# Two-layer attention stack with channel mixing and a gated recurrence

A Trainium2 kernel in raw Bass, and a series of changes to it. Each change is traced through the code, then its result is given.

The kernel runs 16 sequences through attention, a channel-mixing block, a second causal attention with a linear position bias, and a gated recurrence. Each of five engines walks the same software pipeline: a turn has two slots of 32 beats, and `STEPS` lists the work of each beat with an offset to its sequence. PE writes scores into `SC` and `MX`, value products into `AV` and all other products into the three banks of `DN`, taken within the turns in the fixed rotation of `ORDER`. ACT computes exponentials into `P`, DVE takes row maxima and normalizes, Pool does small elementwise work, and SP moves data through DRAM. Semaphores with a fixed count per sequence, awaited through `t.need`, order the hand-overs within the turns.

## The inputs

The reference program's inputs, by name, type and shape:

~~~text
L0_attn_x: float32 [16, 512, 256]
L0_attn_Wq: float32 [256, 256]
L0_attn_bq: float32 [256]
L0_attn_Wk: float32 [256, 256]
L0_attn_bk: float32 [256]
L0_attn_Wv: float32 [256, 256]
L0_attn_bv: float32 [256]
L0_attn_Wo: float32 [256, 256]
L0_attn_bo: float32 [256]
L0_ffn_W_r: float32 [256, 256]
L0_ffn_W_k: float32 [256, 256]
L0_ffn_W_v: float32 [256, 256]
L0_ffn_mu_r: float32 [256]
L0_ffn_mu_k: float32 [256]
L1_attn_q_w: float32 [256, 256]
L1_attn_k_w: float32 [256, 256]
L1_attn_v_w: float32 [256, 256]
L1_attn_o_w: float32 [256, 256]
L1_ffn_wf: float32 [256, 256]
L1_ffn_uf: float32 [256, 256]
L1_ffn_bf: float32 [256]
L1_ffn_wi: float32 [256, 256]
L1_ffn_ui: float32 [256, 256]
L1_ffn_bi: float32 [256]
L1_ffn_wc: float32 [256, 256]
L1_ffn_uc: float32 [256, 256]
L1_ffn_bc: float32 [256]
L1_ffn_wo: float32 [256, 256]
L1_ffn_uo: float32 [256, 256]
L1_ffn_bo: float32 [256]
L1_ffn_in_c: float32 [256]
~~~

## The kernel

This version passes the check below. Parts that the changes do not touch are left out, as marked.

~~~python
import concourse.bass as bass
from concourse import mybir
from contextlib import ExitStack
TERM = 16
Q_TERMS = (0, 1, 2, 0, 1, 0)
K_TERMS = (0, 0, 0, 1, 1, 2)
ROW_EXTRA = 6 * TERM
ROWS_ALIBI = 6
ROW_MAX = ROW_EXTRA + ROWS_ALIBI
ROWS = ROW_MAX + 2
W_NAMES = ("q0", "k0", "v0", "o0", "fr", "fk", "fv", "q1", "k1", "v1", "o1",
           "wf", "uf", "wi", "ui", "wc", "uc", "wo", "uo")
COL_NAMES = ("bq", "bk", "mu_r", "mu_k", "bf", "bi", "bc", "in_c")
ROW_NAMES = ("bv", "bo", "bo_rnn")
BEATS = 32
HALF_MAX = 20
LOOP_START = 2
B_TOTAL = 16
DENSE_BANKS = 3
LAST_BUFFERS = 4
def _steps():
    table = [[[] for _ in range(BEATS)] for _ in (0, 1)]
    def put(slot, beat, kind, layer, off, index=0):
        table[slot][beat].append((kind, layer, off, index))
    for slot in (0, 1):
        e_layer, e_off, m_layer, m_off = SLOTS[slot]
        p_layer, p_off, pm_layer, pm_off = SLOTS[1 - slot]
        before = 0 if slot else -1
        put(slot, 2, "back", p_layer, p_off + before, 3)
        for g in range(3):
            put(slot, 8 * g + 11, "back", e_layer, e_off, g)
        put(slot, 0, "maxT", pm_layer, pm_off + before, 1)
        put(slot, HALF_MAX, "maxT", m_layer, m_off, 0)
    put(0, 2, "norm1", 0, 1)
    put(0, 3, "unit1", 0, 1)
    for k in (0, 1):
        put(0, k, "v", 1, -1, k)
        put(0, 3 + k, "onT", 1, -2, k)
        put(0, 5 + k, "proj", 1, -2, k)
        put(0, 6 + k, "nT1", 0, 1, k)
        put(0, 10 + k, "nT4", 1, -2, k)
        put(0, 25 + 2 * k, "zo", 1, -2, k)
    put(0, 6, "norm4", 1, -2)
    put(0, 7, "unit4", 1, -2)
    for k, beat in enumerate((8, 9, 17, 18)):
        put(0, beat, "qk", 0, 1, k)
        put(0, beat + 2, "mid", 0, 1, k)
    for k, beat in enumerate((11, 13, 15, 19, 21, 23)):
        put(0, beat, "gates", 1, -2, k)
        put(0, beat + 1, "gates_end", 1, -2, k)
    put(0, 24, "recur", 1, -2, 0)
    put(0, 25, "recur", 1, -2, 1)
    for k in (0, 1):
        put(1, 3 + k, "onT", 0, 0, k)
        put(1, 5 + k, "proj", 0, 0, k)
        put(1, 8 + 4 * k, "v", 0, 1, k)
        put(1, 10 + k, "nT2", 0, 0, k)
        put(1, 14 + k, "fk", 0, 0, k)
        put(1, 16 + k, "fr", 0, 0, k)
        put(1, 18 + k, "fv", 0, 0, k)
        put(1, 23 + k, "nT3", 0, 0, k)
# ... lines 62 to 67 left out
    for k in range(4):
        put(1, 25 + k, "qk", 1, 0, k)
        put(1, 27 + k, "mid", 1, 0, k)
    return table
SLOTS = ((0, 0, 1, -1), (1, -1, 0, 1))
BANKED = ("v", "onT", "proj", "nT1", "nT2", "nT3", "nT4", "gates", "zo", "qk", "fk", "fr", "fv", "back", "maxT")
STEPS = _steps()
ORDER = [s for slot in STEPS for beat in slot for s in beat if s[0] in BANKED]
PLACE = {s: n for n, s in enumerate(ORDER)}
assert len(PLACE) == len(ORDER)
IN_TURN = -(-len(ORDER) // DENSE_BANKS) * DENSE_BANKS
ORDER += [None] * (IN_TURN - len(ORDER))
OTHER_EXP = (-2, 1)
OTHER_MAX = (-2, 1)
MAX_COUNTS = (
    (0, 0, 0, 0, 0, 0, 1, 0, 1, 1, 1, 1, 2, 1, 2, 2, 2, 1, 2, 1, 2, 1, 2, 1, 2, 1, 0, 1, 1, 1, 1, 1),
    (1, 1, 1, 1, 1, 1, 1, 0, 0, 1, 1, 1, 0, 0, 1, 2, 2, 2, 1, 0, 0, 1, 0, 1, 1, 2, 2, 2, 2, 1, 1, 1))
assert all(len(c) == BEATS and sum(c) == 32 and sum(c[:HALF_MAX]) >= 16 for c in MAX_COUNTS)
def max_units(slot, beat):
    edge = sum(MAX_COUNTS[slot][:beat])
    units = range(edge, edge + MAX_COUNTS[slot][beat])
    return units[:1], units[1:]
PER_SEQ = dict(x_in=16, res_in=16, bias_added=1, x2_stored=16, x2_in=16, x3_stored=16, zo_stored=16,
               shifted_a=4, shifted=4, square=2, ffn_out=2, keep=1, new=1, state=1)
for _n in "1234":
    PER_SEQ.update({"stats" + _n: 4, "moments" + _n: 4, "eps" + _n: 1, "rstd" + _n: 1, "normed" + _n: 4,
                    f"nT{_n}_full": 2, f"nT{_n}_out": 2})
for _l in "01":
    PER_SEQ.update({k + _l: n for k, n in dict(
        v_full=2, v_out=2, onT_full=2, onT_out=2, proj_full=2, proj_out=2, qk_full=4, qk_high=4, qk_out=4,
        qk_mid=4, qk_low=4, back_full=4, recip=4, back_out=4, maxT_full=2, maxT_out=2, max_high=2, max_low=2,
        av_full=16, av_out=4,
        q_stored=16, k_stored=16, stack_lo=144, stack_hi=144, rows_lo=32, rows_hi=32).items()})
for _l in "01":
    for _b in "ab":
        PER_SEQ.update({k + _b + _l: 32 for k in ("max_full", "max_out", "score_full", "exp_out")})
PER_SEQ.update(gates_full1=6, gates_out1=6, zo_full1=2, zo_out1=2, fk_full0=2, fk_out0=2, fr_full0=2, fr_out0=2,
               fv_full0=2, fv_out0=2)
def freed_by(step):
    kind, layer, _, index = step
    name = kind + "_out" if kind[0] == "n" else f"{kind}_out{layer}"
    signals = [(name, index + 1)]
    if kind == "nT2":
        signals.append(("shifted_a", 2 * index + 2))
    return signals
def sequence_stack_kernel(nc, x, weights, columns, rows, ident_f, ident_b, causal, extra_q, extra_k, out):
    fp32, bf16 = mybir.dt.float32, mybir.dt.bfloat16
    ALU, ACT = mybir.AluOpType, mybir.ActivationFunctionType
    AX_X = mybir.AxisListType.X
    B, S, D = x.shape
    assert B == B_TOTAL
    H, HD = 16, 16
    V_HEAD = HD + 1
    V_ROW = V_HEAD * (H - 1) + 32
    NT = S // 128
    NC = D // 128
    EPS = 1e-5
    SCALE = float(HD) ** -0.5
    parts_dram = [[nc.dram_tensor(f"parts_{n}{layer}", (3, NC * 128, S), bf16, kind="Internal").ap() for n in "qk"]
                  for layer in (0, 1)]
    x2_dram = nc.dram_tensor("x_after_layer0", (B, S, D), fp32, kind="Internal").ap()
    x3_dram = nc.dram_tensor("x_after_attention1", (B, S, D), fp32, kind="Internal").ap()
    zo_dram = nc.dram_tensor("output_gate_input", (B, S, D), fp32, kind="Internal").ap()
    ctx = ExitStack()
    with ctx:
        def sb(name, shape, dt=fp32):
            return ctx.enter_context(nc.sbuf_tensor(name, shape, dt))
        W = sb("W", [128, len(W_NAMES), NC, D])
# ... lines 136 to 139 left out
        idf = sb("idf", [128, 128])
        idb = sb("idb", [128, 128], bf16)
        msk = sb("msk", [128, 128], bf16)
        zero_col = sb("zero_col", [128, 1])
        x_sb = sb("x_sb", [128, NT, D])
# ... lines 145 to 161 left out
        V = [sb(f"V{n}", [128, NT, V_ROW]) for n in (0, 1)]
# ... lines 163 to 165 left out
        P = sb("P", [128, 2, 4, S])
# ... lines 167 to 172 left out
        SC = ctx.enter_context(nc.psum_tensor("SC", [128, 2, S], fp32))
        MX = ctx.enter_context(nc.psum_tensor("MX", [128, 2, S], fp32))
        AV = ctx.enter_context(nc.psum_tensor("AV", [128, S], fp32))
        DN = ctx.enter_context(nc.psum_tensor("DN", [128, DENSE_BANKS, S], fp32))
        sem = {n: ctx.enter_context(nc.semaphore(n)) for n in PER_SEQ}
        for n in ("consts_in", "memsets", "halves", "state_set", "cu_full", "cu_out",
                  "zsum", "ztanh", "zfinal",
                  *(f"z_{n}{p}" for n in ("in", "stored") for p in range(LAST_BUFFERS))):
            sem[n] = ctx.enter_context(nc.semaphore(n))
        def w(name):
            return W[:, W_NAMES.index(name), :, :]
        def c_(name, c):
            i = COL_NAMES.index(name)
            return col[:, i, c:c + 1]
        credited = ("state", "x3_stored", *(f"z_stored{p}" for p in range(LAST_BUFFERS)))
        class Turn:
            def __init__(self, eng):
                self.eng, self.n, self.i = eng, {}, None
            def done(self, ins, name, by=1):
                self.n[name] = self.n.get(name, 0) + by
                ins.then_inc(sem[name], by)
            def need(self, name, off, n):
                value = self.i * PER_SEQ[name] + (off * PER_SEQ[name] + n + (name in credited))
                if isinstance(value, int):
                    value = min(value, B * PER_SEQ[name] + (name in credited))
                else:
                    assert (LOOP_START + off) * PER_SEQ[name] + n + (name in credited) > 0, name
                if not isinstance(value, int) or value > 0:
                    self.eng.wait_ge(sem[name], value)
            def has(self, off):
                return not isinstance(self.i, int) or 0 <= self.i + off < B
            def steps(self, slot, beat):
                for step in STEPS[slot][beat]:
                    if self.has(step[2]):
                        yield step
            def run(self, body):
                for i in range(-1, LOOP_START):
                    self.i = i
                    body()
                self.n = {}
                with self.eng.Fori(LOOP_START, B - 1) as i:
                    self.i = i
                    body()
                for name, n in self.n.items():
                    assert n == PER_SEQ[name], (name, n, PER_SEQ[name])
                for i in (B - 1, B, B + 1):
                    self.i = i
                    body()
        def bank(step):
            return DN[:, PLACE[step] % DENSE_BANKS, :]
        def heads_of_V(layer, k):
            tiles = V[layer][:, 2 * k:2 * k + 2, 0:V_HEAD * H]
            return tiles.rearrange("p t (h d) -> p t h d", d=V_HEAD)[:, :, :, 0:HD]
        def token_tiles(ap):
            return ap.rearrange("p (t d) -> p t d", d=D)
        def dram(ap, i):
            if isinstance(i, int):
                return ap[i].rearrange("(t p) d -> p t d", p=128)
            return ap[bass.ds(i, 1)].rearrange("o (t p) d -> p (o t) d", p=128)
        def gate_in(p):
            return Ks[0][:].rearrange("p h n -> p (h n)").bitcast(fp32)[:, p * NT * D:(p + 1) * NT * D]
        def x_last(p):
            return Qs[0][:].rearrange("p h n -> p (h n)").bitcast(fp32)[:, p * NT * D:(p + 1) * NT * D]
        block = ctx.enter_context(nc.Block())
        @block.sync
        def _(sp):
            for dst, src in ((W[:], weights.rearrange("w (c p) n -> p w c n", p=128)),
# ... lines 240 to 242 left out
                             (Ks[0][ROW_EXTRA:ROWS], extra_k), (Ks[1][ROW_EXTRA:ROWS], extra_k)):
                sp.dma_start(dst, src).then_inc(sem["consts_in"], 16)
            for r in range(len(ROW_NAMES)):
                sp.dma_start(row[:, r, :], rows[r:r + 1, :].partition_broadcast(128)).then_inc(sem["consts_in"], 16)
            t = Turn(sp)
            where = {}
            def at(off):
                return where[off]
            def store_parts(layer, off, sides=(0, 1)):
                for side in sides:
                    t.need(f"qk_low{layer}", off, 2 * side + 2)
                    t.done(sp.dma_start(parts_dram[layer][side].rearrange("t (c p) n -> p t c n", p=128),
                                        parts[:, side]), "qk"[side] + f"_stored{layer}", 16)
            def load_stack(layer, off, hi):
                if hi:
                    for b in "ab":
                        t.need(f"score_full{b}{layer}", off - 1, 32)
                else:
                    t.need(f"q_stored{layer}", off, 16)
                    t.need(f"k_stored{layer}", off, 16)
                heads = slice(8 * hi, 8 * hi + 8)
                for side in (0, 1):
                    src = parts_dram[layer][side]
                    dst = (Qs, Ks)[side][layer]
                    runs = ([(k, p, 1) for k, p in enumerate(K_TERMS)] if side
                            else [(0, 0, 3), (3, 0, 2), (5, 0, 1)])
                    for k, p, m in runs:
                        t.done(sp.dma_start(dst[TERM * k:TERM * (k + m), heads],
                                            src[p:p + m].rearrange("t (d h) n -> (t d) h n", h=H)[:, heads]),
                               ("stack_lo", "stack_hi")[hi] + str(layer), 16)
            def load_max_rows(layer, off, hi):
                t.need(f"maxT_out{layer}", off, hi + 1)
                for part in (0, 1):
                    t.done(sp.dma_start(Qs[layer][ROW_MAX + part:ROW_MAX + part + 1, 8 * hi:8 * hi + 8],
                                        mT[8 * part:8 * part + 8, :]), ("rows_lo", "rows_hi")[hi] + str(layer), 16)
            def slot0():
                if t.has(0):
                    load_max_rows(0, 0, 1)
                if t.has(-1):
                    load_stack(1, -1, 1)
                if t.has(0):
                    t.need("x2_stored", -1, 16)
                    t.done(sp.dma_start(xres[0][:], dram(x, at(0))), "res_in", 16)
                if t.has(1):
                    store_parts(0, 1, (0,))
                if t.has(-1):
                    load_max_rows(1, -1, 0)
                if t.has(-2):
                    t.need("proj_out1", -2, 2)
                    t.done(sp.dma_start(dram(x3_dram, at(-2)), xres[1][:]), "x3_stored", 16)
                if t.has(1):
                    store_parts(0, 1, (1,))
                    load_stack(0, 1, 0)
                if t.has(-2):
                    t.need("zo_out1", -2, 2)
                    t.done(sp.dma_start(dram(zo_dram, at(-2)), gate_r[:]), "zo_stored", 16)
            def slot1():
                if t.has(-1):
                    load_max_rows(1, -1, 1)
                if t.has(1):
                    load_stack(0, 1, 1)
                    load_max_rows(0, 1, 0)
                if t.has(-1):
                    t.need("x3_stored", -2, 16)
                    t.done(sp.dma_start(xres[1][:], dram(x2_dram, at(-1))), "x2_in", 16)
                if t.has(0):
                    t.need("normed3", 0, 4)
                    t.done(sp.dma_start(dram(x2_dram, at(0)), xres[0][:]), "x2_stored", 16)
                    store_parts(1, 0)
                    load_stack(1, 0, 0)
            def turn():
                for off in (-2, -1, 0):
                    where[off] = t.i + off if isinstance(t.i, int) else sp.snap(t.i + off)
                slot0()
                slot1()
            t.run(turn)
            for b in "ab":
                sp.wait_ge(sem[f"score_full{b}0"], 32 * B)
                sp.wait_ge(sem[f"max_full{b}0"], 32 * B)
            sp.wait_ge(sem["x3_stored"], 16 * B + 1)
            sp.wait_ge(sem["zo_stored"], 16 * B)
            with sp.Fori(0, B // LAST_BUFFERS) as i:
                numbers = [sp.snap(LAST_BUFFERS * i + p) for p in range(LAST_BUFFERS)]
                for p, n in enumerate(numbers):
                    sp.wait_ge(sem[f"z_stored{p}"], 16 * i + 1)
                    sp.dma_start(token_tiles(gate_in(p)), dram(zo_dram, n)).then_inc(sem[f"z_in{p}"], 16)
                    sp.dma_start(token_tiles(x_last(p)), dram(x3_dram, n)).then_inc(sem[f"z_in{p}"], 16)
            for p in range(LAST_BUFFERS):
                sp.wait_ge(sem[f"z_stored{p}"], 16 * (B // LAST_BUFFERS) + 1)
        @block.gpsimd
        def _(pool):
            pool.wait_ge(sem["memsets"], N_MEMSETS)
            pool.wait_ge(sem["consts_in"], CONSTS)
            t = Turn(pool)
            def step(kind, layer, off, k):
                if kind[:4] == "norm":
                    n = kind[4]
                    t.need("moments" + n, off, 4)
                    t.done(pool.tensor_tensor(var_eps[:], mom[:, :, 1], eps[:], ALU.add), "eps" + n)
                    t.need("eps" + n, off, 1)
                    t.done(pool.tensor_tensor(rstd[:], var_eps[:], minus_half[:], ALU.pow), "rstd" + n)
                elif kind == "mid":
                    side, c = k // 2, k % 2
                    t.need(f"qk_mid{layer}", off, k + 1)
                    if k == 3:
                        for b in "ab":
                            t.need(f"score_full{b}{layer}", off - 1, 16)
                    t.done(pool.tensor_tensor(parts[:, side, 2, c, :], rest[:, k % 2, :], parts[:, side, 1, c, :],
                                              ALU.subtract), f"qk_low{layer}")
                elif kind == "fk":
                    t.need("fk_out0", off, k + 1)
                    t.done(pool.tensor_tensor(act2[:, k, :], act2[:, k, :], act2[:, k, :], ALU.mult), "square")
            def turn():
                for slot in (0, 1):
                    for beat in range(BEATS):
                        if slot == 0 and beat == 20 and t.has(0):
                            t.need("res_in", 0, 16)
                            for tt in range(NT):
                                ins = pool.tensor_tensor(xres[0][:, tt, :], xres[0][:, tt, :], row[:, 1, :], ALU.add)
                            t.done(ins, "bias_added")
                        for s in t.steps(slot, beat):
                            step(*s)
            t.run(turn)
            pool.wait_ge(sem["cu_out"], 2)
            with pool.Fori(0, B // LAST_BUFFERS) as i:
                for p in range(LAST_BUFFERS):
                    pool.wait_ge(sem[f"z_in{p}"], 32 * i + 32)
                    pool.tensor_tensor(gate_in(p), gate_in(p), h_sb[:].rearrange("p t d -> p (t d)"), ALU.add)\
                        .then_inc(sem["zsum"], 1)
        @block.scalar
        def _(act):
# ... lines 374 to 377 left out
            def exp_unit(layer, off, u):
                g, kt, pair = u // 8, u // 2 % 4, u % 2
                if u >= 4 and pair == 0:
                    t.need(f"av_full{layer}", off, u // 2 - 1)
                elif pair == 0:
                    t.need(f"av_full{1 - layer}", off + OTHER_EXP[layer], 15 + u // 2)
                n = queries(layer, kt)
                for a in (0, 1):
                    t.need(f"score_full{'ab'[a]}{layer}", off, u + 1)
                    t.done(act.activation(P[:, kt % 2, 2 * pair + a, 0:n], SC[:, a, 0:n], ACT.Exp, scale=SCALE),
                           f"exp_out{'ab'[a]}{layer}")
            def unload(layer, off, g):
                if g:
                    t.need(f"back_full{layer}", off, g)
                else:
                    t.need(f"back_full{1 - layer}", off + OTHER_EXP[layer], 4)
                t.need(f"av_full{layer}", off, 4 * g + 4)
                t.done(act.activation(oT[:], AV[:], ACT.Copy), f"av_out{layer}")
            def step(kind, layer, off, k):
                o = bank((kind, layer, off, k)) if kind in BANKED else None
                both = slice(2 * k, 2 * k + 2)
                if kind in ("onT", "nT1", "nT2", "nT3", "nT4"):
                    tag = str(layer) if kind == "onT" else ""
                    t.need(kind + "_full" + tag, off, k + 1)
                    dst = hN[:, k, :] if kind in ("nT1", "nT3") else hT[:, k, 1:S + 1]
                    t.done(act.activation(dst, o, ACT.Copy), kind + "_out" + tag)
                    if kind == "nT2":
                        for m in (1, 0):
                            t.done(act.activation(mix[:, m, k, :], o, ACT.Copy, scale=c_(("mu_r", "mu_k")[m], k)),
                                   "shifted_a")
                elif kind == "qk":
                    side, c = k // 2, k % 2
                    t.need(f"qk_full{layer}", off, k + 1)
                    bias = c_(("bq", "bk")[side], c) if layer == 0 else zero_col[:]
                    t.done(act.activation(parts[:, side, 0, c, :], o, ACT.Identity, bias=bias), f"qk_high{layer}")
                elif kind == "maxT":
                    t.need(f"maxT_full{layer}", off, k + 1)
                    t.done(act.activation(mT[:], o[0:16, :].bitcast(bf16)[:, 0:S], ACT.Copy), f"maxT_out{layer}")
                elif kind == "v" and layer == 1:
                    t.need("v_full1", off, k + 1)
                    t.done(act.activation(heads_of_V(1, k), o.rearrange("p (t h d) -> p t h d", t=2, d=HD), ACT.Copy),
                           "v_out1")
                elif kind == "mid":
                    t.need(f"qk_out{layer}", off, k + 1)
                    t.done(act.activation(parts[:, k // 2, 1, k % 2, :], rest[:, k % 2, :], ACT.Copy), f"qk_mid{layer}")
                elif kind == "fr":
                    if k == 0:
                        t.need("zo_stored", off - 2, 16)
                    t.need("fr_full0", off, k + 1)
                    t.done(act.activation(gate_r[:, both, :], token_tiles(o), ACT.Tanh, scale=0.5), "fr_out0")
                elif kind == "gates_end":
                    gate, c = k // 2, k % 2
                    o = bank(("gates", layer, off, k))
                    t.need("gates_full1", off, k + 1)
                    dst, bias, scale = ((mix[:, 0, c, :], half[:, 0, c:c + 1], 0.5),
                                        (mix[:, 1, c, :], half[:, 1, c:c + 1], 0.5),
                                        (act2[:, c, :], c_("bc", c), 1.0))[gate]
                    t.done(act.activation(dst, o, ACT.Tanh, bias=bias, scale=scale), "gates_out1")
                elif kind == "zo":
                    t.need("zo_full1", off, k + 1)
                    t.done(act.activation(gate_r[:, both, :], token_tiles(o), ACT.Copy), "zo_out1")
            def turn():
                for slot in (0, 1):
                    e_layer, e_off, _, _ = SLOTS[slot]
                    p_layer, p_off, _, _ = SLOTS[1 - slot]
                    before = 0 if slot else -1
                    if slot == 0 and t.has(1):
                        t.need("normed1", 0, 4)
                        t.done(act.dma_start(x_sb[:], dram(x, t.i + 1 if isinstance(t.i, int) else act.snap(t.i + 1))),
                               "x_in", 16)
                    for beat in range(BEATS):
                        if t.has(e_off):
                            exp_unit(e_layer, e_off, beat)
                        if beat == 1 and t.has(p_off + before):
                            unload(p_layer, p_off + before, 3)
                        if beat in (9, 17, 25) and t.has(e_off):
                            unload(e_layer, e_off, beat // 8 - 1)
                        for s in t.steps(slot, beat):
                            step(*s)
            t.run(turn)
            with act.Fori(0, B // LAST_BUFFERS) as i:
                numbers = [act.snap(LAST_BUFFERS * i + p) for p in range(LAST_BUFFERS)]
                def store(p):
                    act.wait_ge(sem["zfinal"], LAST_BUFFERS * i + p + 1)
                    act.dma_start(dram(out, numbers[p]), token_tiles(x_last(p))).then_inc(sem[f"z_stored{p}"], 16)
                for p in range(LAST_BUFFERS):
                    act.wait_ge(sem["zsum"], LAST_BUFFERS * i + p + 1)
# ... lines 465 to 469 left out
        def _(dve):
            for buf, value in ((hT[:, :, 0:1], 0.0), (zero_col[:], 0.0), (V[0][:], 1.0), (V[1][:], 1.0), (minus_half[:], -0.5), (c2[:], 0.0), (eps[:], EPS)):
                dve.memset(buf, value).then_inc(sem["memsets"], 1)
            for i, n in enumerate(credited[1:]):
                dve.memset(credit_cell[:, i:i + 1], 0.0).then_inc(sem[n], 1)
            dve.wait_ge(sem["memsets"], N_MEMSETS)
            dve.wait_ge(sem["consts_in"], CONSTS)
            i_mu, i_f = COL_NAMES.index("mu_r"), COL_NAMES.index("bf")
            dve.tensor_scalar(one_minus[:], col[:, i_mu:i_mu + 2, :], -1.0, 1.0, ALU.mult, ALU.add).then_inc(sem["halves"], 1)
            dve.tensor_scalar(half[:], col[:, i_f:i_f + 2, :], 0.5, None, ALU.mult).then_inc(sem["halves"], 1)
            for name in ("uf", "ui", "uc", "uo"):
                dve.tensor_scalar(w(name), w(name), 0.5, None, ALU.mult).then_inc(sem["halves"], 1)
            for c in range(NC):
                dve.tensor_scalar(c2[:, c, :], c2[:, c, :], c_("in_c", c), 2.0, ALU.add, ALU.mult).then_inc(sem["halves"], 1)
            dve.wait_ge(sem["halves"], N_HALVES)
            dve.memset(credit_cell[:, 1 + LAST_BUFFERS:2 + LAST_BUFFERS], 0.0).then_inc(sem["state"], 1)
            t = Turn(dve)
            def stats(n, off, src, tiles):
                for tt in tiles:
                    t.done(dve.bn_stats(stat[:, tt, :], src[:, tt, :]), "stats" + n)
            def moments(n, off):
                t.need("stats" + n, off, 4)
                dve.memset(wait_cell[:, 1:2], 0.0)
                for tt in range(NT):
                    t.done(dve.bn_aggr(mom[:, tt, :], stat[:, tt, :]), "moments" + n)
            def normed(n, off, src):
                t.need("rstd" + n, off, 1)
                for tt in range(NT):
                    t.done(dve.tensor_scalar(h_sb[:, tt, :], src[:, tt, :], mom[:, tt, 0:1], rstd[:, tt:tt + 1],
                                             ALU.subtract, ALU.mult), "normed" + n)
            def max_unit(layer, off, u):
                pair, qt = u // 4, u % 4
                for a in (0, 1):
                    t.need(f"max_full{'ab'[a]}{layer}", off, u + 1)
                    h = 2 * (pair % 4) + a
                    t.done(dve.reduce_max(mx[layer][:, pair // 4, qt, h:h + 1], MX[:, a, 0:keys(layer, qt)], axis=AX_X),
                           f"max_out{'ab'[a]}{layer}")
            def max_parts(layer, off, hi):
                for b in "ab":
                    t.need(f"max_out{b}{layer}", off, 16 * (hi + 1))
                t.done(dve.tensor_scalar(mparts[:, :, 0, :], mx[layer][:, hi], -1.0, None, ALU.mult), f"max_high{layer}")
                t.need(f"max_high{layer}", off, hi + 1)
                t.done(dve.scalar_tensor_tensor(mparts[:, :, 1, :], mx[layer][:, hi], -1.0, mparts[:, :, 0, :],
                                                ALU.mult, ALU.subtract), f"max_low{layer}")
# ... lines 514 to 588 left out
            def turn():
                for slot in (0, 1):
                    e_layer, e_off, m_layer, m_off = SLOTS[slot]
                    p_layer, p_off, pm_layer, pm_off = SLOTS[1 - slot]
                    before = 0 if slot else -1
                    for beat in range(BEATS):
                        if beat == 0 and t.has(pm_off + before):
                            max_parts(pm_layer, pm_off + before, 1)
                        if beat == HALF_MAX and t.has(m_off):
                            max_parts(m_layer, m_off, 0)
                        first, second = max_units(slot, beat)
                        if t.has(m_off):
                            for u in first:
                                max_unit(m_layer, m_off, u)
                        if beat:
                            for s in t.steps(slot, beat - 1):
                                step(*s)
                        if t.has(m_off):
                            for u in second:
                                max_unit(m_layer, m_off, u)
                    for s in t.steps(slot, BEATS - 1):
                        step(*s)
            t.run(turn)
            for i in range(2):
                dve.wait_ge(sem["cu_full"], i + 1)
                for a in (0, 1):
                    ins = dve.tensor_tensor(h_sb[:, 2 * i + a, :], DN[:, i, a * D:(a + 1) * D], row[:, 2, :], ALU.add)
                ins.then_inc(sem["cu_out"], 1)
            with dve.Fori(0, B // LAST_BUFFERS) as i:
                for p in range(LAST_BUFFERS):
                    dve.wait_ge(sem["ztanh"], LAST_BUFFERS * i + p + 1)
                    dve.tensor_tensor(x_last(p), x_last(p), gate_in(p), ALU.add).then_inc(sem["zfinal"], 1)
        @block.tensor
        def _(pe):
            pe.wait_ge(sem["memsets"], N_MEMSETS)
            pe.wait_ge(sem["consts_in"], CONSTS)
            pe.wait_ge(sem["halves"], N_HALVES)
            t = Turn(pe)
            def take_bank(step):
                n = PLACE[step]
                for back in range(DENSE_BANKS, 2 * IN_TURN, DENSE_BANKS):
                    turns, at = divmod(n - back, IN_TURN)
                    old = ORDER[at]
                    if old is not None and t.has(old[2] + turns):
                        for name, count in freed_by(old):
                            t.need(name, old[2] + turns, count)
                        break
                return bank(step)
            def transposes(o, src, c):
                for tt in range(NT):
                    ins = pe.transpose(o[:, 128 * tt:128 * tt + 128], src[:, tt, 128 * c:128 * c + 128], idf[:])
                return ins
            def features(o, name, c, rhs, start=True, stop=True):
                for kc in range(NC):
                    ins = pe.matmul(o, w(name)[:, kc, 128 * c:128 * c + 128], rhs(kc),
                                    start=start and kc == 0, stop=stop and kc == NC - 1)
                return ins
            def tokens(o, name, i, lhs):
                for a in (0, 1):
                    for kc in range(NC):
                        ins = pe.matmul(o[:, a * D:(a + 1) * D], lhs(kc, slice(128 * (2 * i + a), 128 * (2 * i + a) + 128)),
                                        w(name)[:, kc, :], start=kc == 0, stop=kc == NC - 1)
                return ins
            def hT_all(kc):
                return hT[:, kc, 1:S + 1]
            def hN_all(kc):
                return hN[:, kc, :]
            def hN_tile(kc, tile):
                return hN[:, kc, tile]
            def hT_tile(kc, tile):
                return hT[:, kc, 1 + tile.start:1 + tile.stop]
            def step(kind, layer, off, k):
                L = str(layer)
                if kind == "gates_end":
                    t.need("nT4_out", off, 2)
                    t.done(features(bank(("gates", layer, off, k)), "w" + "fic"[k // 2], k % 2, hT_all, start=False),
                           "gates_full1")
                if kind not in BANKED:
                    return
                o = take_bank((kind, layer, off, k))
                if kind[:2] == "nT":
                    t.need("normed" + kind[2], off, 4)
                    t.done(transposes(o, h_sb, k), kind + "_full")
                elif kind == "onT":
                    t.need("back_out" + L, off, 2 * k + 2)
                    t.done(transposes(o, on[layer], k), "onT_full" + L)
                elif kind == "proj":
                    t.need("onT_out" + L, off, 2)
                    t.done(tokens(o, "o" + L, k, hT_tile), "proj_full" + L)
                elif kind == "qk":
                    t.need(("nT1_out", "nT3_out")[layer], off, 2)
                    t.done(features(o, "qk"[k // 2] + L, k % 2, hN_all), "qk_full" + L)
                elif kind == "v":
                    t.done(tokens(o, "v" + L, k, hN_tile), "v_full" + L)
                elif kind == "fk":
                    t.need("shifted", off, 2)
                    t.done(features(o, "fk", k, lambda kc: mix[:, 1, kc, :]), "fk_full0")
                elif kind == "fr":
                    t.need("shifted", off, 4)
                    t.done(tokens(o, "fr", k, lambda kc, tile: mix[:, 0, kc, tile]), "fr_full0")
                elif kind == "fv":
                    t.need("square", off, 2)
                    t.done(tokens(o, "fv", k, lambda kc, tile: act2[:, kc, tile]), "fv_full0")
                elif kind == "gates":
                    t.need("state", off - 1, 1)
                    features(o, "u" + "fic"[k // 2], k % 2, lambda kc: c2[:, kc, :], stop=False)
                elif kind == "zo":
                    t.done(tokens(o, "wo", k, hT_tile), "zo_full1")
                elif kind == "maxT":
                    t.need("max_low" + L, off, k + 1)
                    for tt in range(NT):
                        ins = pe.transpose(o[0:16, :].bitcast(bf16)[:, 128 * tt:128 * tt + 128],
                                           mparts[:, tt].rearrange("p a h -> p (a h)"), idb[:])
                    t.done(ins, "maxT_full" + L)
                elif kind == "back":
                    t.need("av_out" + L, off, k + 1)
                    for tt in range(NT):
                        ins = pe.transpose(o[:, 128 * tt:128 * tt + 128], oT[:, 128 * tt:128 * tt + 128], idf[:])
                    t.done(ins, "back_full" + L)
            def max_scores(layer, off, u, a):
                pair, qt = u // 4, u % 4
                if u == a == 0:
                    t.need(f"stack_lo{layer}", off, 144)
                if u == 16 and a == 0:
                    t.need(f"stack_hi{layer}", off, 144)
                if u:
                    t.need(f"max_out{'ab'[a]}{layer}", off, u)
                else:
                    t.need(f"max_out{'ab'[a]}{1 - layer}", off + OTHER_MAX[layer], 32)
                n = keys(layer, qt)
                K = ROW_MAX if layer else ROW_EXTRA
                h = 2 * pair + a
                ins = pe.matmul(MX[:, a, 0:n], Qs[layer][0:K, h, 128 * qt:128 * qt + 128], Ks[layer][0:K, h, 0:n],
                                start=True, stop=layer == 0)
                if layer == 1:
                    ins = pe.matmul(MX[:, a, n - 128:n], idb[:], msk[:], start=False, stop=True)
                t.done(ins, f"max_full{'ab'[a]}{layer}")
            def exp_scores(layer, off, u, a):
                g, kt, pair = u // 8, u // 2 % 4, u % 2
                if u in (0, 16) and a == 0:
                    t.need(f"rows_{'hi' if u else 'lo'}{layer}", off, 32)
                if u:
                    t.need(f"exp_out{'ab'[a]}{layer}", off, u)
                else:
                    t.need(f"exp_out{'ab'[a]}{1 - layer}", off + OTHER_EXP[layer], 32)
                n = queries(layer, kt)
                h = 4 * g + 2 * pair + a
                ins = pe.matmul(SC[:, a, 0:n], Ks[layer][0:ROWS, h, 128 * kt:128 * kt + 128],
                                Qs[layer][0:ROWS, h, S - n:S], start=True, stop=layer == 0)
                if layer == 1:
                    ins = pe.matmul(SC[:, a, 0:128], msk[:], idb[:], start=False, stop=True)
                t.done(ins, f"score_full{'ab'[a]}{layer}")
            def with_values(layer, off, m):
                g, kt = m // 4, m % 4
                for b in "ab":
                    t.need(f"exp_out{b}{layer}", off, 2 * m + 2)
                if g and kt == 0:
                    t.need(f"av_out{layer}", off, g)
                elif kt == 0:
                    t.need(f"av_out{1 - layer}", off + OTHER_EXP[layer], 4)
                n = queries(layer, kt)
                for j in range(4):
                    ins = pe.matmul(AV[32 * j:32 * j + 32, S - n:S], V[layer][:, kt, V_HEAD * (4 * g + j):V_HEAD * (4 * g + j) + 32],
                                    P[:, kt % 2, j, 0:n], start=kt == 0, stop=kt == NT - 1)
                t.done(ins, f"av_full{layer}")
            def turn():
                for slot in (0, 1):
                    e_layer, e_off, m_layer, m_off = SLOTS[slot]
                    p_layer, p_off, _, _ = SLOTS[1 - slot]
                    before = 0 if slot else -1
                    for beat in range(BEATS):
                        first, second = max_units(slot, beat)
                        for a in (0, 1):
                            if t.has(e_off):
                                exp_scores(e_layer, e_off, beat, a)
                        if beat == 0 and t.has(p_off + before):
                            with_values(p_layer, p_off + before, 15)
                        if beat and beat % 2 == 0 and t.has(e_off):
                            with_values(e_layer, e_off, beat // 2 - 1)
                        if t.has(m_off):
                            for u in first:
                                for a in (0, 1):
                                    max_scores(m_layer, m_off, u, a)
                        for s in t.steps(slot, beat):
                            step(*s)
                        if t.has(m_off):
                            for u in second:
                                for a in (0, 1):
                                    max_scores(m_layer, m_off, u, a)
            t.run(turn)
            pe.wait_ge(sem["state"], B + 1)
            pe.wait_ge(sem["zo_out1"], 2 * B)
            for i in range(2):
                tokens(DN[:, i, :], "uo", i, lambda kc, tile: c2[:, kc, tile]).then_inc(sem["cu_full"], 1)
N_MEMSETS = 7
N_HALVES = 8
CONSTS = 16 * 12
def queries(layer, kt):
    return 512 - 128 * kt if layer else 512
def keys(layer, qt):
    return 128 * (qt + 1) if layer else 512
def _split(a, dtype):
    import numpy as np
    parts = []
    for _ in range(3):
        p = a.astype(dtype)
        parts.append(p)
        a = a - p.astype(np.float64)
    return parts
def _constants():
    import numpy as np
    bf = mybir.dt.np(mybir.dt.bfloat16)
    H, S = 16, 512
    ratio = 2.0 ** (-8.0 / H)
    slopes = np.array([ratio ** (i + 1) for i in range(H)], np.float32).astype(np.float64)
    line = 4.0 * slopes[:, None] * np.arange(S)[None, :]
    n = ROWS - ROW_EXTRA
    q = np.zeros((2, n, H, S), bf)
    k = np.zeros((n, H, S), bf)
    for i, (kp, qp) in enumerate(zip(_split(line, bf), _split(-line, bf))):
        q[1, i], k[i] = 1.0, kp
        q[1, 3 + i], k[3 + i] = qp, 1.0
# ... lines 811 to 814 left out
def kernel(**inputs):
# ... lines 816 to 833 left out
    args = [nc.dram_tensor(n, v.shape, mybir.dt.from_np(v.dtype), kind="ExternalInput").ap()
            for n, v in arrays.items()]
    out = nc.dram_tensor("out", arrays["x"].shape, mybir.dt.float32, kind="ExternalOutput").ap()
# ... lines 837 to 840 left out
~~~

## The check

Each version is built for the chip and then run in the instruction-level simulator with its race detector on. The run must end, and the outputs must be finite and agree with the reference within bounds. A version can fail by a data race (a PSUM bank conflict among them), a semaphore race, a deadlock, NaN or inf, wrong values, a read of memory that it has not written, or a refusal by the build. The simulator fills memory that was never written with NaN and refuses most reads of bytes that still belong to an earlier tile.

## Change 1, to the kernel above

~~~diff
--- before.py
+++ after.py
@@ -280,6 +280,9 @@
                     load_max_rows(0, 0, 1)
                 if t.has(-1):
                     load_stack(1, -1, 1)
+                if t.has(-2):
+                    t.need("x3_stored", -3, 16)
+                    t.done(sp.dma_start(xres[1][:], dram(x2_dram, at(-2))), "x2_in", 16)
                 if t.has(0):
                     t.need("x2_stored", -1, 16)
                     t.done(sp.dma_start(xres[0][:], dram(x, at(0))), "res_in", 16)
@@ -302,9 +305,6 @@
                 if t.has(1):
                     load_stack(0, 1, 1)
                     load_max_rows(0, 1, 0)
-                if t.has(-1):
-                    t.need("x3_stored", -2, 16)
-                    t.done(sp.dma_start(xres[1][:], dram(x2_dram, at(-1))), "x2_in", 16)
                 if t.has(0):
                     t.need("normed3", 0, 4)
                     t.done(sp.dma_start(dram(x2_dram, at(0)), xres[0][:]), "x2_stored", 16)
~~~

The change moves the load of `x2_dram` into `xres[1]` from `slot1` at offset -1 to `slot0` at offset -2 of the following turn, with its `x3_stored` wait now at offset -3. Two things are to be checked: whether the `x2_stored` write of that sequence has landed before the moved load reads it, and whether `xres[1]` is free and `x2_in` reachable without a cycle of waits on SP.

In `slot1` of turn s the `x2_stored` write for sequence s is followed by `store_parts(1, 0)` and `load_stack(1, 0, 0)`, which waits for the full `q_stored1` and `k_stored1`. These writes have 128 partitions outermost, so each uses all 16 DMA engines. By the Trainium skill's page "DMA: Bandwidth & Descriptors", an engine's semaphore increment lands only after every earlier write of that engine. The rows are thus in DRAM within turn s, and the moved load reads them in turn s+2, for sequence 15 too.

The `x3_stored` DMA of sequence i-3 was issued in turn i-1, and `t.need("x3_stored", -3, 16)` awaits it; at i = 2 it asks for 1, the credit. The `proj` and `norm4` entries of that sequence lie in slot 0 of turn i-1. `load_max_rows(1, -1, 1)` in the following `slot1` awaits `maxT_out1`, which stands behind DVE's `max_parts` at slot 1 beat 0. In its own slot the load follows, besides that `x3_stored` wait, only waits for `maxT_out0` of beat 0 and `score_full` of the slot before, while `proj` stands at beat 5. No circle forms.

Verdict: it passes the check.

Result: the version passed the check.

## Change 2, on top of change 1

~~~diff
--- before.py
+++ after.py
@@ -80,8 +80,8 @@
 OTHER_EXP = (-2, 1)
 OTHER_MAX = (-2, 1)
 MAX_COUNTS = (
-    (0, 0, 0, 0, 0, 0, 1, 0, 1, 1, 1, 1, 2, 1, 2, 2, 2, 1, 2, 1, 2, 1, 2, 1, 2, 1, 0, 1, 1, 1, 1, 1),
-    (1, 1, 1, 1, 1, 1, 1, 0, 0, 1, 1, 1, 0, 0, 1, 2, 2, 2, 1, 0, 0, 1, 0, 1, 1, 2, 2, 2, 2, 1, 1, 1))
+    (0, 0, 0, 0, 0, 1, 1, 0, 1, 1, 1, 1, 2, 1, 2, 2, 2, 1, 1, 1, 2, 1, 2, 1, 2, 1, 0, 1, 1, 1, 1, 1),
+    (1, 1, 1, 1, 1, 1, 1, 0, 0, 1, 1, 1, 0, 0, 1, 2, 2, 2, 1, 0, 0, 1, 1, 1, 1, 2, 2, 2, 2, 1, 1, 0))
 assert all(len(c) == BEATS and sum(c) == 32 and sum(c[:HALF_MAX]) >= 16 for c in MAX_COUNTS)
 def max_units(slot, beat):
     edge = sum(MAX_COUNTS[slot][:beat])
@@ -311,7 +311,7 @@
                     store_parts(1, 0)
                     load_stack(1, 0, 0)
             def turn():
-                for off in (-2, -1, 0):
+                for off in (-2, 0):
                     where[off] = t.i + off if isinstance(t.i, int) else sp.snap(t.i + off)
                 slot0()
                 slot1()
@@ -761,20 +761,19 @@
                         for a in (0, 1):
                             if t.has(e_off):
                                 exp_scores(e_layer, e_off, beat, a)
+                            if t.has(m_off):
+                                for u in first:
+                                    max_scores(m_layer, m_off, u, a)
                         if beat == 0 and t.has(p_off + before):
                             with_values(p_layer, p_off + before, 15)
                         if beat and beat % 2 == 0 and t.has(e_off):
                             with_values(e_layer, e_off, beat // 2 - 1)
                         if t.has(m_off):
-                            for u in first:
+                            for u in second:
                                 for a in (0, 1):
                                     max_scores(m_layer, m_off, u, a)
                         for s in t.steps(slot, beat):
                             step(*s)
-                        if t.has(m_off):
-                            for u in second:
-                                for a in (0, 1):
-                                    max_scores(m_layer, m_off, u, a)
             t.run(turn)
             pe.wait_ge(sem["state"], B + 1)
             pe.wait_ge(sem["zo_out1"], 2 * B)
~~~

The change adjusts `MAX_COUNTS`, interleaves the first `max_scores` with `exp_scores` on PE, issues the second ones before the beat's steps, and drops offset -1 from `where`. Two things are to be checked: whether every `max_scores` waits only on a `max_out` that DVE reaches without needing a later PE step, and whether every `at` lookup on SP still uses an offset held in `where`.

In beat b DVE runs its `first` unit, then `t.steps(slot, beat - 1)`, then `second`. On PE `max_scores` of unit u waits for `max_out` to reach u, which is DVE unit u-1. A first unit of beat b needs no more than the second unit of beat b-1, behind DVE's entries of beat b-2; PE issued its own entries through b-1 before beat b. A second unit needs the first unit of its own beat, which DVE takes ahead of the entries of b-1. Unit 0 needs 32 from the other layer, all in the slot before, and its `stack_lo1` at beat 5 comes from the end of the previous `slot1`. Both rows of `MAX_COUNTS` sum to 32, with 18 in the first 20 beats, so `max_parts` at `HALF_MAX` finds its 16.

On SP `at(0)` serves `res_in` and `x2_stored`; `at(-2)` serves `x2_in`, `x3_stored` and `zo_stored`. The tuple `(-2, 0)` fills both keys in every turn, integer or snapped, so each lookup finds its entry.

Verdict: it passes the check.

Result: the version passed the check.

## Change 3, on top of change 2

~~~diff
--- before.py
+++ after.py
@@ -106,10 +106,7 @@
 def freed_by(step):
     kind, layer, _, index = step
     name = kind + "_out" if kind[0] == "n" else f"{kind}_out{layer}"
-    signals = [(name, index + 1)]
-    if kind == "nT2":
-        signals.append(("shifted_a", 2 * index + 2))
-    return signals
+    return name, index + 1
 def sequence_stack_kernel(nc, x, weights, columns, rows, ident_f, ident_b, causal, extra_q, extra_k, out):
     fp32, bf16 = mybir.dt.float32, mybir.dt.bfloat16
     ALU, ACT = mybir.AluOpType, mybir.ActivationFunctionType
@@ -630,8 +627,8 @@
                     turns, at = divmod(n - back, IN_TURN)
                     old = ORDER[at]
                     if old is not None and t.has(old[2] + turns):
-                        for name, count in freed_by(old):
-                            t.need(name, old[2] + turns, count)
+                        name, count = freed_by(old)
+                        t.need(name, old[2] + turns, count)
                         break
                 return bank(step)
             def transposes(o, src, c):
~~~

The change makes `freed_by` return one signal per step, so that `take_bank` waits for `nT2_out` and no longer for `shifted_a` on a bank used by `nT2`. Two things are to be checked: whether both ACT reads of that bank into `mix` are ordered before the PE writes of its next step, and whether for every other kind the single signal follows the last read of its bank.

On ACT an `nT2` step reads its bank three times: the copy into `hT`, which raises `nT2_out`, then `for m in (1, 0)` two copies into `mix`, which raise `shifted_a`. In `ORDER`, `nT2` k = 0 (slot 1, beat 10) has place 35 and `v` of layer 0, k = 1 (beat 12) has place 38. Both are 2 modulo 3, so both use `DN[:, 2, :]`.

In turn 0 `take_bank` for that `v` waits for `nT2_out` at 1, and the `v` branch adds no wait. Layer 1 has no sequence yet, so no `exp_scores` wait ties PE to ACT's later work. Between the two steps PE awaits `normed2`, the `v_out0` of beat 8, and `max_out` for DVE unit 8, which DVE runs ahead of its entries of beat 9. The `mix` copies can still be reading when `tokens` writes. The Trainium skill's page "PSUM — Partial Sum Buffer" calls this a collision the hardware does not arbitrate.

For every other kind `freed_by` already gave only `(name, index + 1)`, so those banks keep their waits.

Verdict: it fails with a data race.

Result: the version failed with a data race.

~~~text
PsumBankConflict: PSUM bank conflict (core 0): PE WRITE(DN) and the earlier Activation READ(DN) both use PSUM bank 7, partitions 0-31, and nothing orders them: the earlier instruction is Activation instruction #97 and engine PE is only synchronized with Activation instructions through #95. Two engines may not access one 2048-byte PSUM bank within the same 32-partition quadrant at the same time, reads included and whether or not their bytes overlap (here partitions 0-127 on Activation and 0-127 on PE): the bank is one single-ported RAM per partition and the hardware does not arbitrate. On trn2 the NEFF runs to completion and NRT reports TRAINIUM_NC_ERROR_TYPE_PSUM_COLLISION (NRT_EXEC_COMPLETED_WITH_ERR, code 1004), a colliding read can return corrupted data and a colliding Activation or DVE write is mostly dropped; measured for every pairing of a PE write, an Activation read or write and a DVE read or write in one block, clean across quadrants and across banks. Order the two with a semaphore wait, or put them on different banks. (neuron-cc's scheduler fences such pairs, in a pass concourse does not run; Tile serializes the accesses to each PSUM bank.)
[cut]
~~~

## Change 4, on top of change 1

~~~diff
--- before.py
+++ after.py
@@ -13,6 +13,7 @@
 COL_NAMES = ("bq", "bk", "mu_r", "mu_k", "bf", "bi", "bc", "in_c")
 ROW_NAMES = ("bv", "bo", "bo_rnn")
 BEATS = 32
+AV_LAG = (2, 3)
 HALF_MAX = 20
 LOOP_START = 2
 B_TOTAL = 16
@@ -26,7 +27,7 @@
         e_layer, e_off, m_layer, m_off = SLOTS[slot]
         p_layer, p_off, pm_layer, pm_off = SLOTS[1 - slot]
         before = 0 if slot else -1
-        put(slot, 2, "back", p_layer, p_off + before, 3)
+        put(slot, AV_LAG[p_layer], "back", p_layer, p_off + before, 3)
         for g in range(3):
             put(slot, 8 * g + 11, "back", e_layer, e_off, g)
         put(slot, 0, "maxT", pm_layer, pm_off + before, 1)
@@ -34,22 +35,22 @@
     put(0, 2, "norm1", 0, 1)
     put(0, 3, "unit1", 0, 1)
     for k in (0, 1):
-        put(0, k, "v", 1, -1, k)
-        put(0, 3 + k, "onT", 1, -2, k)
-        put(0, 5 + k, "proj", 1, -2, k)
-        put(0, 6 + k, "nT1", 0, 1, k)
-        put(0, 10 + k, "nT4", 1, -2, k)
-        put(0, 25 + 2 * k, "zo", 1, -2, k)
-    put(0, 6, "norm4", 1, -2)
-    put(0, 7, "unit4", 1, -2)
-    for k, beat in enumerate((8, 9, 17, 18)):
+        put(0, 1 + k, "v", 1, -1, k)
+        put(0, 4 + k, "onT", 1, -2, k)
+        put(0, 6 + k, "proj", 1, -2, k)
+        put(0, 7 + k, "nT1", 0, 1, k)
+        put(0, 11 + k, "nT4", 1, -2, k)
+        put(0, 26 + 2 * k, "zo", 1, -2, k)
+    put(0, 7, "norm4", 1, -2)
+    put(0, 8, "unit4", 1, -2)
+    for k, beat in enumerate((9, 10, 18, 19)):
         put(0, beat, "qk", 0, 1, k)
         put(0, beat + 2, "mid", 0, 1, k)
-    for k, beat in enumerate((11, 13, 15, 19, 21, 23)):
+    for k, beat in enumerate((12, 14, 16, 20, 22, 24)):
         put(0, beat, "gates", 1, -2, k)
         put(0, beat + 1, "gates_end", 1, -2, k)
-    put(0, 24, "recur", 1, -2, 0)
-    put(0, 25, "recur", 1, -2, 1)
+    put(0, 25, "recur", 1, -2, 0)
+    put(0, 26, "recur", 1, -2, 1)
     for k in (0, 1):
         put(1, 3 + k, "onT", 0, 0, k)
         put(1, 5 + k, "proj", 0, 0, k)
@@ -80,15 +81,15 @@
 OTHER_EXP = (-2, 1)
 OTHER_MAX = (-2, 1)
 MAX_COUNTS = (
-    (0, 0, 0, 0, 0, 0, 1, 0, 1, 1, 1, 1, 2, 1, 2, 2, 2, 1, 2, 1, 2, 1, 2, 1, 2, 1, 0, 1, 1, 1, 1, 1),
-    (1, 1, 1, 1, 1, 1, 1, 0, 0, 1, 1, 1, 0, 0, 1, 2, 2, 2, 1, 0, 0, 1, 0, 1, 1, 2, 2, 2, 2, 1, 1, 1))
+    (0, 0, 0, 0, 0, 1, 1, 1, 0, 1, 1, 1, 1, 2, 1, 2, 2, 2, 1, 1, 1, 2, 1, 2, 1, 2, 1, 0, 1, 1, 1, 1),
+    (1, 1, 1, 1, 1, 1, 1, 0, 0, 1, 1, 1, 0, 0, 1, 2, 2, 2, 1, 0, 0, 1, 1, 1, 1, 2, 2, 2, 2, 1, 1, 0))
 assert all(len(c) == BEATS and sum(c) == 32 and sum(c[:HALF_MAX]) >= 16 for c in MAX_COUNTS)
 def max_units(slot, beat):
     edge = sum(MAX_COUNTS[slot][:beat])
     units = range(edge, edge + MAX_COUNTS[slot][beat])
     return units[:1], units[1:]
 PER_SEQ = dict(x_in=16, res_in=16, bias_added=1, x2_stored=16, x2_in=16, x3_stored=16, zo_stored=16,
-               shifted_a=4, shifted=4, square=2, ffn_out=2, keep=1, new=1, state=1)
+               shifted_a=4, shifted=4, square=2, ffn_out=2, keep=1, new=1, state=1, masked=16)
 for _n in "1234":
     PER_SEQ.update({"stats" + _n: 4, "moments" + _n: 4, "eps" + _n: 1, "rstd" + _n: 1, "normed" + _n: 4,
                     f"nT{_n}_full": 2, f"nT{_n}_out": 2})
@@ -311,7 +312,7 @@
                     store_parts(1, 0)
                     load_stack(1, 0, 0)
             def turn():
-                for off in (-2, -1, 0):
+                for off in (-2, 0):
                     where[off] = t.i + off if isinstance(t.i, int) else sp.snap(t.i + off)
                 slot0()
                 slot1()
@@ -334,6 +335,7 @@
             pool.wait_ge(sem["memsets"], N_MEMSETS)
             pool.wait_ge(sem["consts_in"], CONSTS)
             t = Turn(pool)
+            zero_fill = pool.to_reg(0.0)
             def step(kind, layer, off, k):
                 if kind[:4] == "norm":
                     n = kind[4]
@@ -352,9 +354,20 @@
                 elif kind == "fk":
                     t.need("fk_out0", off, k + 1)
                     t.done(pool.tensor_tensor(act2[:, k, :], act2[:, k, :], act2[:, k, :], ALU.mult), "square")
+            def mask(off, m):
+                for b in "ab":
+                    t.need(f"exp_out{b}1", off, 2 * m + 2)
+                pool.tensor_tensor(wait_cell[:, 0:1], minus_half[:, 0:1], minus_half[:, 0:1], ALU.add)
+                block_ = P[:, m % 2, :, 0:128]
+                t.done(pool.affine_select(out=block_, in_=block_, pattern=[[0, 4], [1, 128]], base=0,
+                                          channel_multiplier=-1, compare_op=ALU.is_ge, fill=zero_fill), "masked")
             def turn():
                 for slot in (0, 1):
                     for beat in range(BEATS):
+                        if slot == 0 and beat == 0 and t.has(-2):
+                            mask(-2, 15)
+                        if slot == 1 and beat and beat % 2 == 0 and t.has(-1):
+                            mask(-1, beat // 2 - 1)
                         if slot == 0 and beat == 20 and t.has(0):
                             t.need("res_in", 0, 16)
                             for tt in range(NT):
@@ -448,10 +461,11 @@
                     for beat in range(BEATS):
                         if t.has(e_off):
                             exp_unit(e_layer, e_off, beat)
-                        if beat == 1 and t.has(p_off + before):
+                        if beat == AV_LAG[p_layer] - 1 and t.has(p_off + before):
                             unload(p_layer, p_off + before, 3)
-                        if beat in (9, 17, 25) and t.has(e_off):
-                            unload(e_layer, e_off, beat // 8 - 1)
+                        g, rest_beats = divmod(beat - AV_LAG[e_layer] - 7, 8)
+                        if g >= 0 and rest_beats == 0 and t.has(e_off):
+                            unload(e_layer, e_off, g)
                         for s in t.steps(slot, beat):
                             step(*s)
             t.run(turn)
~~~

The change shifts most slot 0 steps by a beat, retimes `unload` through `AV_LAG`, adjusts `MAX_COUNTS`, and has Pool run `mask` over `P`, raising `masked`. Two things are to be checked: whether each `mask` access to `P` is ordered against the reads in `with_values` and the next writes in `exp_unit`, and whether the retimed `unload` and `back` agree with PE on `av_full` and `av_out`.

In turn 1, slot 1, `exp_unit` units 0 and 1 of layer 1 fill the four blocks of `P[:, 0]` and bring `exp_outa1` and `exp_outb1` to 2. Pool's `mask(-1, 0)` at beat 2 waits for those counts and rewrites `P[:, 0, :, 0:128]` in place, raising `masked`. PE's `with_values(1, -1, 0)`, at beat 2 as well, waits for the same 2 and for `av_out0` at 8, then reads `P[:, kt % 2, j, 0:n]`. It awaits only `exp_out` and `av_out`. Pool's write and PE's read of columns 0 to 127 wait for the same `exp_out` counts and not for each other, so they run unordered.

A second gap lies behind it: `exp_unit(4)` refills `P[:, 0]` once `av_full1` is 1, without `masked`, so a late select could put old values over new ones. That `av_full1` comes from the `with_values` above, so the read is met first.

The retiming itself agrees. `unload` of layer 1 at beats 10, 18 and 26 follows PE's m = 3, 7 and 11 at beats 8, 16 and 24, and the last `unload` at beat 2 precedes `back` at beat 3.

Verdict: it fails with a data race.

Result: the version failed with a data race.

~~~text
RaceCondition: Single-core race (core 0)
READ(P) without proper synchronization with prior op WRITE(P) which is Pool instruction #43, but this READ is only synchronized with Pool instructions through #41.
Prior Instruction I-540 :  PL TensorScalarAffineSelect out=[dt.float32@P_set:[[4096, 128], [512, 4], [1, 128]]] in=[R[Pool_zero], dt.float32@P_set:[[4096, 128], [512, 4], [1, 128]]] base=0 pattern=[[0, 4], [1, 128]] channel_multiplier=-1 compare_op=AluOpType.is_ge fill_value=nan  update:S[masked]++1
Current Instruction I-6201 :  PE Matmult wait:S[av_out0]>=8 out=[dt.float32@AV_set:[[512, 32], [1, 512]]] in=[dt.float32@P_set:[[4096, 128], [1, 512]], dt.float32@V1_set:[[1148, 128], [1, 32]]] start_tensor_calc=True stop_tensor_calc=False tile_size=(128, 32) tile_position=(0, 0) 
~~~

## Change 5, to the kernel above

~~~diff
--- before.py
+++ after.py
@@ -13,6 +13,7 @@
 COL_NAMES = ("bq", "bk", "mu_r", "mu_k", "bf", "bi", "bc", "in_c")
 ROW_NAMES = ("bv", "bo", "bo_rnn")
 BEATS = 32
+AV_LAG = (2, 3)
 HALF_MAX = 20
 LOOP_START = 2
 B_TOTAL = 16
@@ -26,7 +27,7 @@
         e_layer, e_off, m_layer, m_off = SLOTS[slot]
         p_layer, p_off, pm_layer, pm_off = SLOTS[1 - slot]
         before = 0 if slot else -1
-        put(slot, 2, "back", p_layer, p_off + before, 3)
+        put(slot, AV_LAG[p_layer], "back", p_layer, p_off + before, 3)
         for g in range(3):
             put(slot, 8 * g + 11, "back", e_layer, e_off, g)
         put(slot, 0, "maxT", pm_layer, pm_off + before, 1)
~~~

The change adds `AV_LAG` and uses it to place the last `back` step, which moves layer 1's from beat 2 to beat 3 of slot 0. Two things are to be checked: whether the `back_out` that `onT` awaits comes from a DVE step that is reached without a cycle of waits, and whether `ORDER` and `PLACE` still match the sequence in which PE takes the banks of `DN`.

In slot 0 `p_layer` is 1, so `back` index 3 stands at beat 3; in slot 1 it stays at 2. `onT` k = 0 at beat 3 waits for `back_out1` at 2, from indices 0 and 1 of the slot before; k = 1 at beat 4 waits for 4. PE issues index 3 in beat 3 after `av_out1` reaches 4, which ACT's `unload` raises at beat 1. DVE takes the entries of beat 3 in its beat 4, `back` first, and `MAX_COUNTS[0]` is 0 through beat 5. The `norm1` entry now ahead of it has no PE branch, and ACT issues its `x_sb` load before beat 0. ACT refills `oT` at beat 9, after `back_full1` is 4. The waits close no circle.

`ORDER` and PE both walk the lists of `STEPS`. Slot 0 beat 2 held `back` as its only banked entry, and beat 3 lists `back` ahead of `onT`. The run `v`, `back`, `onT`, `onT` keeps places 2, 3, 4, 5 and `IN_TURN` is unchanged. `back` takes bank 0 after `maxT` at place 0, freed by ACT's `maxT_out0` of beat 0.

Verdict: it passes the check.

Result: the version passed the check.

## Change 6, on top of change 2

~~~diff
--- before.py
+++ after.py
@@ -13,6 +13,7 @@
 COL_NAMES = ("bq", "bk", "mu_r", "mu_k", "bf", "bi", "bc", "in_c")
 ROW_NAMES = ("bv", "bo", "bo_rnn")
 BEATS = 32
+AV_LAG = (2, 3)
 HALF_MAX = 20
 LOOP_START = 2
 B_TOTAL = 16
@@ -26,7 +27,7 @@
         e_layer, e_off, m_layer, m_off = SLOTS[slot]
         p_layer, p_off, pm_layer, pm_off = SLOTS[1 - slot]
         before = 0 if slot else -1
-        put(slot, 2, "back", p_layer, p_off + before, 3)
+        put(slot, AV_LAG[p_layer], "back", p_layer, p_off + before, 3)
         for g in range(3):
             put(slot, 8 * g + 11, "back", e_layer, e_off, g)
         put(slot, 0, "maxT", pm_layer, pm_off + before, 1)
@@ -34,22 +35,22 @@
     put(0, 2, "norm1", 0, 1)
     put(0, 3, "unit1", 0, 1)
     for k in (0, 1):
-        put(0, k, "v", 1, -1, k)
-        put(0, 3 + k, "onT", 1, -2, k)
-        put(0, 5 + k, "proj", 1, -2, k)
-        put(0, 6 + k, "nT1", 0, 1, k)
-        put(0, 10 + k, "nT4", 1, -2, k)
-        put(0, 25 + 2 * k, "zo", 1, -2, k)
-    put(0, 6, "norm4", 1, -2)
-    put(0, 7, "unit4", 1, -2)
-    for k, beat in enumerate((8, 9, 17, 18)):
+        put(0, 1 + k, "v", 1, -1, k)
+        put(0, 4 + k, "onT", 1, -2, k)
+        put(0, 6 + k, "proj", 1, -2, k)
+        put(0, 7 + k, "nT1", 0, 1, k)
+        put(0, 11 + k, "nT4", 1, -2, k)
+        put(0, 26 + 2 * k, "zo", 1, -2, k)
+    put(0, 7, "norm4", 1, -2)
+    put(0, 8, "unit4", 1, -2)
+    for k, beat in enumerate((9, 10, 18, 19)):
         put(0, beat, "qk", 0, 1, k)
         put(0, beat + 2, "mid", 0, 1, k)
-    for k, beat in enumerate((11, 13, 15, 19, 21, 23)):
+    for k, beat in enumerate((12, 14, 16, 20, 22, 24)):
         put(0, beat, "gates", 1, -2, k)
         put(0, beat + 1, "gates_end", 1, -2, k)
-    put(0, 24, "recur", 1, -2, 0)
-    put(0, 25, "recur", 1, -2, 1)
+    put(0, 25, "recur", 1, -2, 0)
+    put(0, 26, "recur", 1, -2, 1)
     for k in (0, 1):
         put(1, 3 + k, "onT", 0, 0, k)
         put(1, 5 + k, "proj", 0, 0, k)
@@ -80,7 +81,7 @@
 OTHER_EXP = (-2, 1)
 OTHER_MAX = (-2, 1)
 MAX_COUNTS = (
-    (0, 0, 0, 0, 0, 1, 1, 0, 1, 1, 1, 1, 2, 1, 2, 2, 2, 1, 1, 1, 2, 1, 2, 1, 2, 1, 0, 1, 1, 1, 1, 1),
+    (0, 0, 0, 0, 0, 1, 1, 1, 0, 1, 1, 1, 1, 2, 1, 2, 2, 2, 1, 1, 1, 2, 1, 2, 1, 2, 1, 0, 1, 1, 1, 1),
     (1, 1, 1, 1, 1, 1, 1, 0, 0, 1, 1, 1, 0, 0, 1, 2, 2, 2, 1, 0, 0, 1, 1, 1, 1, 2, 2, 2, 2, 1, 1, 0))
 assert all(len(c) == BEATS and sum(c) == 32 and sum(c[:HALF_MAX]) >= 16 for c in MAX_COUNTS)
 def max_units(slot, beat):
@@ -88,7 +89,7 @@
     units = range(edge, edge + MAX_COUNTS[slot][beat])
     return units[:1], units[1:]
 PER_SEQ = dict(x_in=16, res_in=16, bias_added=1, x2_stored=16, x2_in=16, x3_stored=16, zo_stored=16,
-               shifted_a=4, shifted=4, square=2, ffn_out=2, keep=1, new=1, state=1)
+               shifted_a=4, shifted=4, square=2, ffn_out=2, keep=1, new=1, state=1, masked=16)
 for _n in "1234":
     PER_SEQ.update({"stats" + _n: 4, "moments" + _n: 4, "eps" + _n: 1, "rstd" + _n: 1, "normed" + _n: 4,
                     f"nT{_n}_full": 2, f"nT{_n}_out": 2})
@@ -334,6 +335,7 @@
             pool.wait_ge(sem["memsets"], N_MEMSETS)
             pool.wait_ge(sem["consts_in"], CONSTS)
             t = Turn(pool)
+            zero_fill = pool.to_reg(0.0)
             def step(kind, layer, off, k):
                 if kind[:4] == "norm":
                     n = kind[4]
@@ -352,6 +354,13 @@
                 elif kind == "fk":
                     t.need("fk_out0", off, k + 1)
                     t.done(pool.tensor_tensor(act2[:, k, :], act2[:, k, :], act2[:, k, :], ALU.mult), "square")
+            def mask(off, m):
+                for b in "ab":
+                    t.need(f"exp_out{b}1", off, 2 * m + 2)
+                pool.tensor_tensor(wait_cell[:, 0:1], minus_half[:, 0:1], minus_half[:, 0:1], ALU.add)
+                block_ = P[:, m % 2, :, 0:128]
+                t.done(pool.affine_select(out=block_, in_=block_, pattern=[[0, 4], [1, 128]], base=0,
+                                          channel_multiplier=-1, compare_op=ALU.is_ge, fill=zero_fill), "masked")
             def turn():
                 for slot in (0, 1):
                     for beat in range(BEATS):
@@ -734,14 +743,15 @@
                 n = queries(layer, kt)
                 h = 4 * g + 2 * pair + a
                 ins = pe.matmul(SC[:, a, 0:n], Ks[layer][0:ROWS, h, 128 * kt:128 * kt + 128],
-                                Qs[layer][0:ROWS, h, S - n:S], start=True, stop=layer == 0)
-                if layer == 1:
-                    ins = pe.matmul(SC[:, a, 0:128], msk[:], idb[:], start=False, stop=True)
+                                Qs[layer][0:ROWS, h, S - n:S], start=True, stop=True)
                 t.done(ins, f"score_full{'ab'[a]}{layer}")
             def with_values(layer, off, m):
                 g, kt = m // 4, m % 4
-                for b in "ab":
-                    t.need(f"exp_out{b}{layer}", off, 2 * m + 2)
+                if layer:
+                    t.need("masked", off, m + 1)
+                else:
+                    for b in "ab":
+                        t.need(f"exp_out{b}0", off, 2 * m + 2)
                 if g and kt == 0:
                     t.need(f"av_out{layer}", off, g)
                 elif kt == 0:
@@ -764,16 +774,17 @@
                             if t.has(m_off):
                                 for u in first:
                                     max_scores(m_layer, m_off, u, a)
-                        if beat == 0 and t.has(p_off + before):
+                        if beat == AV_LAG[p_layer] - 2 and t.has(p_off + before):
                             with_values(p_layer, p_off + before, 15)
-                        if beat and beat % 2 == 0 and t.has(e_off):
-                            with_values(e_layer, e_off, beat // 2 - 1)
+                        m, odd = divmod(beat - AV_LAG[e_layer], 2)
+                        if m >= 0 and not odd and t.has(e_off):
+                            with_values(e_layer, e_off, m)
+                        for s in t.steps(slot, beat):
+                            step(*s)
                         if t.has(m_off):
                             for u in second:
                                 for a in (0, 1):
                                     max_scores(m_layer, m_off, u, a)
-                        for s in t.steps(slot, beat):
-                            step(*s)
             t.run(turn)
             pe.wait_ge(sem["state"], B + 1)
             pe.wait_ge(sem["zo_out1"], 2 * B)
~~~

The change defines `mask` on Pool, drops the `msk` matmul from `exp_scores`, makes layer 1's `with_values` wait on `masked`, retimes layer 1's `with_values` and last `back` by `AV_LAG`, and puts most other slot 0 steps a beat later. Two things are to be checked: whether the ACT `unload` beats fit the `with_values` beats on PE without a cycle through `av_full`, and whether Pool raises `masked` for every unit that `with_values` awaits.

For layer 1 PE now runs `with_values` m at beat 3 + 2m. ACT's `unload` at beat 9 wants `av_full1` at 4, which m = 3 gives at PE beat 9; m = 15 at beat 1 of slot 0 gives the 16 awaited at ACT beat 1. No circle arises there. On Pool `mask` is only defined: `turn` issues the `bias_added` work and calls `step`, so `masked` stays 0. PE's first layer-1 `with_values`, turn 1 slot 1 beat 3, wants 1 and would stall.

An earlier event decides. `exp_scores` no longer adds `msk` to `SC[:, a, 0:128]`, the diagonal block, while `max_scores` still does, so query 0's maximum covers key 0 alone. `line` is 4 times slope times position and `SCALE` is 0.25, so a score gains slope times (key - query). Head 0 has slope 2^-0.5; key 127 against query 0 gains 89.8. Where the other score terms differ little, its exponential is near 1e39, past fp32's 3.4e38. Head 0, `kt` 0 is unit 0 at beat 0, with no wait on `masked`, so ACT produces inf before PE's stall can end the run.

Verdict: it produces NaN or inf.

Result: the version produced NaN or inf.

~~~text
NonfiniteError: dt.float32@SC_set:[[1024, 128], [1, 512]]_acted has 4 nonfinite elements, 0.006103515625%
~~~
